# A change to a kernel

A Trainium2 kernel in raw Bass. Each change is traced through the code before it is run; then its result is given, and at the end why.

## The inputs

From the reference program:

~~~python
kernel_name = 'mk_decoder_postln_d1_seqx_r8_951b7f'
~~~

The reference program's inputs, by name, type and shape:

~~~text
x: float32 [32, 64, 256]
ctx_512: float32 [32, 64, 64]
L0_attn_Wq: float32 [256, 256]
L0_attn_Wk: float32 [256, 256]
L0_attn_Wv: float32 [256, 256]
L0_attn_Wg: float32 [256, 256]
L0_attn_Wp: float32 [256, 256]
L0_xattn_Wq: float32 [2048, 256]
L0_xattn_w_kc_q: float32 [16, 128, 192]
L0_xattn_w_kc_kv: float32 [16, 128, 64]
L0_xattn_W_qr: float32 [16, 192, 64]
L0_xattn_W_kr: float32 [16, 64, 64]
L0_xattn_Wo: float32 [256, 2048]
L0_ffn_gate_weight: float32 [32, 256]
L0_ffn_gate_up_proj: float32 [32, 192, 256]
L0_ffn_down_proj: float32 [32, 256, 96]
L0_ffn_layer_alpha: float32 []
~~~

## The kernel

This version passes the check below. Parts that the changes do not touch are left out, as marked.

~~~python
from contextlib import ExitStack
import numpy as np
import concourse.bass as bass
from concourse import mybir
F32 = mybir.dt.float32
F32R = mybir.dt.float32r
I32 = mybir.dt.int32
ALU = mybir.AluOpType
ACT = mybir.ActivationFunctionType
AX = mybir.AxisListType.X
P = 128
D = 256
KC = D // P
SEQ = 64
TOKENS = 32 * SEQ
TILES = 4
BT = TILES * P
BLOCKS = TOKENS // BT
SEQS = BT // SEQ
PAIRS = 8
DC = 64
DQ = 192
HALF = DQ // 2
EXPERTS = 32
INTER = 96
TOPK = 8
TAU = 0.05
GROUP = 4
ROWS = GROUP * INTER // P
SHARE = INTER // ROWS
GROUPS = EXPERTS // GROUP
GW = GROUP * INTER
LN_EPS = 1e-5
RMS_EPS = float(np.finfo(np.float32).eps)
RSQRT_SEED = 1597463007.0
def build(nc, a, out, c_dram):
    ctx = ExitStack()
    sb = lambda stack, name, shape, dt=F32: stack.enter_context(nc.sbuf_tensor(name, shape, dt))
    sem = lambda name: ctx.enter_context(nc.semaphore(name))
# ... lines 40 to 70 left out
    alpha = sb(att, "alpha", [P, 1])
    small = sb(att, "small", [P, 160])
    stats = sb(att, "stats", [P, TILES, 6])
    rt = sb(att, "rt", [P, 4, TILES, EXPERTS])
    top = sb(att, "top", [P, TILES, TOPK])
    rs = sb(att, "rs", [P, 8, TILES])
    ss = small[:, 0:4]
    nt = small[:, 12:24].rearrange("p (k t) -> p k t", t=4)
    mv = small[:, 4:12].rearrange("p (t c) -> p t c", c=2)
    mx = small[:, 24:56].rearrange("p (k h) -> p k h", h=16)
    sm = small[:, 56:88].rearrange("p (k h) -> p k h", h=16)
    neg = small[:, 88:89]
    qT, kT, gT = qkgv[:, 0:2], qkgv[:, 2:4], qkgv[:, 4:6]
    v = qkgv[:, 6:8].rearrange("p a (t d) -> p (a t) d", d=D)
    e = prod[:, 0:4, :].rearrange("p (k a) n -> p k (a n)", k=2)
    flat = roped[:, :, :, :].rearrange("p a b n -> p (a b n)")
    at = flat[:, 0:2048].rearrange("p (k r s) -> p k r s", k=2, s=P)
    ct = flat[:, 2048:3072].rearrange("p (r s) -> p r s", s=P)
    raw_wq = lq[:, :, :].rearrange("p r n -> p (r n)").rearrange("p (h c) -> p h c", h=16)
    raw_kcq = flat.rearrange("p (h q) -> p h q", h=16)
    x2f = x2T_all[:, :, :].rearrange("p c n -> p (c n)")
    l_qr = x2f[:, 0:3072].rearrange("p (r t n) -> p r t n", r=PAIRS, t=3)
    r_kr = x2f[:, 3072:4096].rearrange("p (r n) -> p r n", r=PAIRS)
    raw_wo = x2f.rearrange("p (h n) -> p h n", h=16)
    raw_kv = prod[:, 0:2, :].rearrange("p a n -> p (a n)").rearrange("p (h d) -> p h d", h=16)
    raw_w = [prod[:, i, :].rearrange("p (c n) -> p c n", n=D) for i in range(2, 6)]
    att.close()
    ffn = ExitStack()
# ... lines 99 to 109 left out
    h_lo = sb(ffn, "h_lo", [P, 3, BT], F32R)
    res = sb(ffn, "res", [P, BLOCKS, TILES, D])
    fst = sb(ffn, "fst", [P, TILES, 6])
    fsm = sb(ffn, "fsm", [P, 24])
    fscale = sb(ffn, "fscale", [P, BLOCKS, 2, TILES])
    fmv = fsm[:, 0:8].rearrange("p (t c) -> p t c", c=2)
    fnt = fsm[:, 8:20].rearrange("p (k t) -> p k t", t=4)
    ffn.close()
    acc = x2T_all
    GU = KC * 2 * GW
    def gate_up(w, kc, gu, j):
        o = (kc * 2 + gu) * GW + j * P
        return w[:, o:o + P]
    def down(w, j, m):
        o = GU + j * D + m * P
        return w[:, o:o + P]
    ps = ctx.enter_context(nc.psum_tensor("ps", [P, 8, 512], F32))
    bank = lambda i: ps[:, i, :]
    LOGITS = ps[:, 7, KC * P:KC * P + TILES * EXPERTS]
    LAST_LOGITS = ps[:, 4, 0:TILES * EXPERTS]
    s_ident, s_tables = sem("ident_loaded"), sem("tables_loaded")
    s_const, s_raw0, s_raw1, s_raw2, s_raw3 = map(sem, ("const_loaded", "raw_w_loaded", "raw_a_loaded", "raw_m_loaded", "raw_u_loaded"))
    s_whi, s_wlo = sem("w_hi_ready"), sem("w_lo_ready")
    s_zero = sem("zeros_ready")
    s_aps, s_ahi, s_alo = sem("a_in_psum"), sem("a_hi_ready"), sem("a_lo_ready")
    s_mps, s_m = sem("m_in_psum"), sem("m_ready")
    s_ups, s_u = sem("u_in_psum"), sem("u_ready")
    s_xb, s_xbfree = sem("x_loaded"), sem("x_buffer_free")
    s_kv, s_kvfree = sem("kv_loaded"), sem("kv_buffer_free")
    s_ss = sem("square_sums_ready")
    s_xn = sem("xn_ready")
# ... lines 141 to 164 left out
    s_fload = [sem("even_expert_weights_loaded"), sem("odd_expert_weights_loaded")]
    s_fhi, s_flo = sem("expert_weights_hi"), sem("expert_weights_lo")
    s_ctp, s_cT, s_cdram = sem("cT_in_psum"), sem("cT_ready"), sem("cT_stored")
    s_cb = [[sem(f"routing_rows_{w}_{n}_loaded") for n in range(BLOCKS)] for w in range(2)]
    s_yhi, s_ylo = sem("y_hi_ready"), sem("y_lo_ready")
    s_g, s_up = sem("gate_in_psum"), sem("up_in_psum")
    s_sg, s_su, s_hc = sem("silu_ready"), sem("silu_up_ready"), sem("hidden_ready")
    s_hhi, s_hlo = sem("hidden_hi_ready"), sem("hidden_lo_ready")
    s_d, s_acc = sem("down_step_done"), sem("accumulated")
    s_ft, s_scale, s_res, s_out = sem("ffn_out_in_psum"), sem("final_scale_ready"), sem("result_ready"), sem("result_stored")
    class Own:
        def __init__(self, eng, s):
            self.eng, self.s, self.n = eng, s, 0
        def step(self, ins):
            ins.then_inc(self.s, 1)
            self.n += 1
            return self.n
        def need(self, n=None):
            self.eng.wait_ge(self.s, self.n if n is None else n)
        def restart(self):
            self.need()
            self.eng.sem_clear(self.s)
            self.n = 0
    def split_matmuls(pe, dst, l_hi, l_lo, r_hi, r_lo, first, last, check=False):
        pe.matmul(dst, l_hi, r_hi, start=first, stop=False, skip_group_check=check)
        pe.matmul(dst, l_hi, r_lo, start=False, stop=False, skip_group_check=check)
        return pe.matmul(dst, l_lo, r_hi, start=False, stop=last, skip_group_check=check)
    def rsqrt(dve, own, value, y, t):
        own.need()
        own.step(dve.tensor_scalar(y.bitcast(I32), value.bitcast(I32), -0.5, RSQRT_SEED, ALU.mult, ALU.add))
        for _ in range(4):
            own.need()
            own.step(dve.tensor_tensor(t, y, y, ALU.mult))
            own.need()
            own.step(dve.scalar_tensor_tensor(out=t, in0=t, scalar=-0.5, in1=value, op0=ALU.mult, op1=ALU.mult))
            own.need()
            own.step(dve.scalar_tensor_tensor(out=y, in0=t, scalar=1.5, in1=y, op0=ALU.add, op1=ALU.mult))
    STEPS = 2 * BLOCKS * ROWS
    NB = 2 * BLOCKS
    def place(k):
        return k // (BLOCKS * ROWS) % 2, k // ROWS % BLOCKS, k % ROWS
    cols = lambda n: slice(n * BT, (n + 1) * BT)
    def over_groups(eng, body):
        body(0, True, False)
        with eng.Fori(0, GROUPS // 2 - 2) as i:
            body(i + 1, False, False)
        body(GROUPS // 2 - 1, False, True)
    C_BANKS = (6, 7, 5, 4)
    def turn_c(pe, n):
        if n == LAST:
            pe.wait_ge(s_c, BLOCKS)
        else:
            pe.wait_ge(s_kept, 32 * LAST + 1)
        for t in range(TILES):
            src = rt[:, 3, t, :] if n == LAST else c_all[:, TILES * n + t, :]
            mm = pe.transpose(ps[0:EXPERTS, C_BANKS[n], t * P:(t + 1) * P], src, ident[:])
        mm.then_inc(s_ctp, 1)
    def cT_out(act, n):
        act.wait_ge(s_q, 24 * BLOCKS)
        act.wait_ge(s_ctp, n + 1)
        act.activation(cT[0:EXPERTS, cols(n)], ps[0:EXPERTS, C_BANKS[n], :], ACT.Copy).then_inc(s_cT, 1)
    def y_hi_out(act, n):
        src = x2T[:] if n == LAST else x2T_all[:, :, cols(n)]
        if n == LAST:
            act.wait_ge(s_x2T, 4 * BLOCKS)
        else:
            act.wait_ge(s_q, 24 * BLOCKS)
            act.wait_ge(s_kept, 32 * LAST + 1)
        act.activation(y_hi[:, :, cols(n)], src, ACT.Copy).then_inc(s_yhi, 1)
    def y_lo_out(pool, n):
        src = x2T[:] if n == LAST else x2T_all[:, :, cols(n)]
        pool.wait_ge(s_yhi, n + 1)
        pool.tensor_tensor(y_lo[:, :, cols(n)], src, y_hi[:, :, cols(n)].bitcast(F32), ALU.subtract).then_inc(s_ylo, 1)
    def f_hi_out(act, w, part):
        s = slice(part * 768, (part + 1) * 768)
        act.activation(f_hi[:, w, s], f_raw[:, w, s], ACT.Copy).then_inc(s_fhi, 1)
    def f_lo_out(pool, w, g):
        pool.wait_ge(s_fhi, g * 3 + 3)
        pool.tensor_tensor(f_lo[:, w], f_raw[:, w], f_hi[:, w].bitcast(F32), ALU.subtract).then_inc(s_flo, 1)
    def h_lo_out(eng, done, k, used=True):
        eng.wait_ge(s_hhi, done + 1)
        if used:
            eng.wait_ge(s_d, done - 2)
        if eng is nc.gpsimd and k == POOL_STEP:
            eng.wait_ge(s_hlo, done)
        eng.tensor_tensor(h_lo[:, k % 3], hc[:, k % 2], h_hi[:, k % 3].bitcast(F32), ALU.subtract).then_inc(s_hlo, 1)
    TURN_C = 7
    X2_STEP, LOGITS_STEP, ROUTE_STEPS = 0, 1, (2, 4, 5)
    FINAL_BANKS = (4, 4, 0, 2)
    POOL_STEP = 17
    FINAL_STEP = 19
    def ffn_scalar(act, x2T_out):
        def body(it, first, last):
            base = it * STEPS
            def hi(k):
                act.wait_ge(s_hc, base + k + 1)
                if not first or k >= 3:
                    act.wait_ge(s_d, base + k - 2)
                act.activation(h_hi[:, k % 3], hc[:, k % 2], ACT.Copy).then_inc(s_hhi, 1)
            for k in range(STEPS):
                act.wait_ge(s_g, base + k + 1)
                if not first or k >= 2:
                    act.wait_ge(s_su, base + k - 1)
                act.activation(sg[:, k % 2], bank(2 * (k % 2)), ACT.Silu).then_inc(s_sg, 1)
                if not first or k >= 1:
                    hi(k - 1)
                if first and k == X2_STEP:
                    x2T_out(LAST, 2, 7)
                    x2T_out(LAST, 3, 5)
                if first and k == LOGITS_STEP:
                    act.wait_ge(s_lsub, BLOCKS)
                    act.activation(rt[:, 1], rt[:, 0], ACT.Exp).then_inc(s_lexp, 1)
                if first and k == 3:
                    y_hi_out(act, LAST)
                if first and k == TURN_C:
                    cT_out(act, LAST)
                if 4 <= k < 7:
                    if k == 4:
                        act.wait_ge(s_fload[1], it * 32 + 32)
                    f_hi_out(act, 1, k - 4)
                if 14 <= k < 17 and not last:
                    if k == 14:
                        act.wait_ge(s_fload[0], it * 32 + 64)
                        act.wait_ge(s_d, base + STEPS // 2)
                    f_hi_out(act, 0, k - 14)
                if last and k == FINAL_STEP + 3:
                    final_apply(0)
            if last:
                hi(STEPS - 1)
                final_apply(1)
                final_apply(2)
                final_apply(3)
        def final_apply(n):
            f = FINAL_BANKS[n]
            y = ps[:, f:f + 2, :].rearrange("p k (t d) -> p (k t) d", d=D)
            act.wait_ge(s_scale, n + 1)
            for t in range(TILES):
                act.activation(res[:, n, t], y[:, t], ACT.Identity, bias=fscale[:, n, 1, t:t + 1],
                               scale=fscale[:, n, 0, t:t + 1]).then_inc(s_res, 1)
        over_groups(act, body)
    def ffn_pool(pool):
        y_lo_out(pool, LAST)
        def body(it, first, last):
            f_lo_out(pool, 1, 2 * it + 1)
            if not last:
                f_lo_out(pool, 0, 2 * it + 2)
            else:
                for k in range(POOL_STEP, STEPS):
                    h_lo_out(pool, it * STEPS + k, k)
        over_groups(pool, body)
    def ffn_sync(sp, keep_x2):
        def load(w, g):
            sp.dma_start(f_raw[:, w, 0:GU], a["L0_ffn_gate_up_proj"][g]).then_inc(s_fload[w], 16)
            sp.dma_start(f_raw[:, w, GU:], a["L0_ffn_down_proj"][g]).then_inc(s_fload[w], 16)
        def load_c(w, g, n):
            rows = c_dram[g, :, cols(n)].unsqueeze(1).broadcast_to((GROUP, SHARE, BT))
            sp.dma_start(cb[:, w, cols(n)], rows).then_inc(s_cb[w][n], 16)
        def store_c(n):
            sp.wait_ge(s_cT, n + 1)
            sp.dma_start(c_dram.rearrange("g e t -> (g e) t")[:, cols(n)], cT[0:EXPERTS, cols(n)]).then_inc(s_cdram, 16)
            sp.wait_ge(s_cdram, 16 * n + 16)
            load_c(0, 0, n)
            load_c(1, 1, n)
# ... lines 328 to 336 left out
        with sp.Fori(0, GROUPS // 2 - 1) as it:
            for w in range(2):
                sp.wait_ge(s_flo, 2 * it + w + 1)
                load(w, 2 * it + w + 2)
            for w in range(2):
                for n in range(BLOCKS):
                    sp.wait_ge(s_hc, it * STEPS + w * (STEPS // 2) + ROWS * (n + 1))
                    load_c(w, 2 * it + w + 2, n)
        for n in range(BLOCKS):
            sp.wait_ge(s_res, TILES * (n + 1))
            sp.dma_start(out[n], res[:, n]).then_inc(s_out, 16)
        sp.wait_ge(s_out, 16 * BLOCKS)
    def ffn_vector(dve, own, shift_logits, route):
        dve.sem_inc(s_acc, 1)
        def final_norm(n, part):
            f = FINAL_BANKS[n]
            y = ps[:, f:f + 2, :].rearrange("p k (t d) -> p (k t) d", d=D)
            own.need()
            if part == 0:
                dve.wait_ge(s_ft, n + 1)
                for t in range(TILES):
                    own.step(dve.bn_stats(fst[:, t, :], y[:, t]))
            else:
                for t in range(TILES):
                    own.step(dve.bn_aggr(fmv[:, t, :], fst[:, t, :]))
                own.need()
                own.step(dve.tensor_scalar(fnt[:, 0], fmv[:, :, 1], LN_EPS, None, ALU.add))
                rsqrt(dve, own, fnt[:, 0], fscale[:, n, 0], fnt[:, 2])
                own.need()
                dve.scalar_tensor_tensor(out=fscale[:, n, 1], in0=fmv[:, :, 0], scalar=-1.0, in1=fscale[:, n, 0],
                                         op0=ALU.mult, op1=ALU.mult).then_inc(s_scale, 1)
                dve.wait_ge(s_scale, n + 1)
        def body(it, first, last):
            base = it * STEPS
            def lo(k):
                h_lo_out(dve, base + k, k, not first or k >= 3)
            def accumulate(nb):
                n = nb % BLOCKS
                if first and nb == LAST:
                    dve.wait_ge(s_kept, 32 * LAST + 17)
                dve.wait_ge(s_d, base + ROWS * (nb + 1))
                dve.wait_ge(s_acc, it * NB + nb + 1)
                dve.tensor_tensor(acc[:, :, cols(n)], acc[:, :, cols(n)], ps[:, 6:8, :], ALU.add).then_inc(s_acc, 1)
            for k in range(STEPS):
                if (k - 5) % ROWS == 0 and (not first or k >= 5):
                    accumulate((k - 5) // ROWS)
                w, n, j = place(k)
                dve.wait_ge(s_sg, base + k + 1)
                dve.wait_ge(s_up, base + k + 1)
                dve.tensor_tensor(su[:, k % 2], sg[:, k % 2], bank(2 * (k % 2) + 1), ALU.mult).then_inc(s_su, 1)
                if j == 0:
                    dve.wait_ge(s_cb[w][n], it * 16 + 16)
                if last and k >= POOL_STEP + 2:
                    dve.wait_ge(s_hlo, base + k - 1)
                dve.wait_ge(s_su, base + k + 1)
                dve.tensor_tensor(hc[:, k % 2], su[:, k % 2], cb[:, w, cols(n)], ALU.mult).then_inc(s_hc, 1)
                if (not first or k >= 1) and not (last and k > POOL_STEP):
                    lo(k - 1)
                if first and k == LOGITS_STEP:
                    shift_logits(LAST, LAST_LOGITS)
                if first and k in ROUTE_STEPS:
                    route(LAST, ROUTE_STEPS.index(k))
                if last and k in (FINAL_STEP + 1, FINAL_STEP + 2):
                    final_norm(0, k - FINAL_STEP - 1)
                if last and k == FINAL_STEP + 4:
                    final_norm(1, 0)
            if last:
                final_norm(1, 1)
                final_norm(2, 0)
                final_norm(2, 1)
                accumulate(NB - 1)
                final_norm(3, 0)
                final_norm(3, 1)
        over_groups(dve, body)
    def ffn_tensor(pe, turn_x2, logits):
        def body(it, first, last):
            base = it * STEPS
            def up(k):
                w, n, j = place(k)
                f = 2 * (k % 2)
                if k % (STEPS // 2) == 0:
                    pe.wait_ge(s_fhi, 3 * (2 * it + w) + 3)
                    pe.wait_ge(s_flo, 2 * it + w + 1)
# ... lines 420 to 423 left out
                if first and k == 1:
                    pe.wait_ge(s_at, 4 * BLOCKS)
                if not first or k >= 2:
                    pe.wait_ge(s_su, base + k - 1)
                for gu, s in ((0, s_g), (1, s_up)):
# ... lines 429 to 432 left out
            def dn(k):
                w, n, j = place(k)
                pe.wait_ge(s_hlo, base + k + 1)
                if first and k == 0:
                    pe.wait_ge(s_r2, 4 * BLOCKS)
                    pe.wait_ge(s_x2T, 4 * BLOCKS)
                if j == 0:
                    pe.wait_ge(s_acc, it * NB + k // ROWS + 1)
                for m in range(KC):
                    mm = split_matmuls(pe, bank(6 + m), down(f_hi[:, w], j, m), down(f_lo[:, w], j, m),
                                       h_hi[:, k % 3], h_lo[:, k % 3], j == 0, j == ROWS - 1)
                mm.then_inc(s_d, 1)
            def turn_out(n):
                pe.wait_ge(s_acc, GROUPS * BLOCKS - BLOCKS + n + 2)
                if n == 1:
                    pe.wait_ge(s_res, TILES)
                if n >= 2:
                    pe.wait_ge(s_su, GROUPS * BLOCKS * ROWS + n - LAST)
# ... lines 451 to 481 left out
    LAST = BLOCKS - 1
    def over_blocks(eng, linear, pairs, cross):
        linear(0)
        pairs(0, False, True)
        with eng.Fori(0, LAST - 1) as b:
            cross(b, True)
            pairs(b + 1, True, True)
        cross(LAST - 1, True)
        pairs(LAST, True, False)
        cross(LAST, False)
    @block.sync
    def _(sp):
        def load_x(b):
            sp.dma_start(xb[:], a["x"][b]).then_inc(s_xb, 16)
        def load_kv(b):
            for h in range(2):
                sp.dma_start(kv[64 * h:64 * h + 64, :, :], a["ctx_512"][b]).then_inc(s_kv, 16)
        load_x(0)
        sp.dma_start(ident[:], a["ident"]).then_inc(s_ident, 16)
        for i, name in enumerate(("L0_attn_Wq", "L0_attn_Wk", "L0_attn_Wv", "L0_attn_Wg")):
            sp.dma_start(raw_w[i], a[name]).then_inc(s_raw0, 16)
        qr, kr = a["L0_xattn_W_qr"], a["L0_xattn_W_kr"]
        sp.wait_ge(s_zero, 1)
        for dst, src in (
            (l_qr[0:64, :, 0, 0:96], qr[:, :, 0, 0:96]), (l_qr[0:64, :, 1, 0:96], qr[:, :, 0, 96:192]),
            (l_qr[64:128, :, 0, 96:128], qr[:, :, 1, 0:32]), (l_qr[64:128, :, 1, 96:128], qr[:, :, 1, 96:128]),
            (l_qr[64:128, :, 2, 0:64], qr[:, :, 1, 32:96]), (l_qr[64:128, :, 2, 64:128], qr[:, :, 1, 128:192]),
            (r_kr[0:64, :, 0:64], kr[:, :, 0, :]), (r_kr[64:128, :, 64:128], kr[:, :, 1, :]),
        ):
            sp.dma_start(dst, src).then_inc(s_raw2, 16)
        for dst, name in ((mask[:], "mask"), (ropek[:], "ropek"), (wp[:], "L0_attn_Wp")):
            sp.dma_start(dst, a[name]).then_inc(s_const, 16)
        load_kv(0)
        sp.dma_start(raw_kcq, a["L0_xattn_w_kc_q"]).then_inc(s_raw1, 16)
        sp.dma_start(raw_wq, a["L0_xattn_Wq"]).then_inc(s_raw1, 16)
        sp.wait_ge(s_wlo, 4)
        sp.dma_start(raw_kv, a["L0_xattn_w_kc_kv"]).then_inc(s_raw3, 16)
        for dst, name in ((ropeq[:], "ropeq"), (rev_index[:], "rev_index"), (gate_w[:], "L0_ffn_gate_weight")):
            sp.dma_start(dst, a[name]).then_inc(s_tables, 16)
        sp.dma_start(alpha[:], a["L0_ffn_layer_alpha"].broadcast_to((P, 1))).then_inc(s_tables, 16)
        sp.wait_ge(s_mps, PAIRS)
        sp.dma_start(raw_wo, a["L0_xattn_Wo"]).then_inc(s_raw3, 16)
        def keep_x2(b):
            sp.wait_ge(s_x2T, 4 * b + 4)
            sp.dma_start(x2T_all[:, :, bass.ts(b, BT)], x2T[:]).then_inc(s_kept, 16)
        def keep_c(b):
            sp.wait_ge(s_c, b + 1)
            sp.dma_start(c_all[:, bass.ts(b, TILES), :], rt[:, 3, :, :]).then_inc(s_kept, 16)
        def next_kv(b):
            sp.wait_ge(s_bd, 2 * b + 2)
            load_kv(b + 1)
        def next_x(b):
            sp.wait_ge(s_r1, 2 * b + 2)
            load_x(b + 1)
# ... lines 536 to 546 left out
    def _(pool):
        pool.memset(x2f, 0.0).then_inc(s_zero, 1)
        pool.memset(bd[:, :, :], 0.0).then_inc(s_zero, 1)
        pool.wait_ge(s_const, 3 * 16)
        pool.wait_ge(s_zero, 2)
        cosk = ropek[:, 0, :].unsqueeze(1).broadcast_to((P, SEQS, DC))
        def rope_kv(b):
            pool.wait_ge(s_kv, 32 * b + 32)
            for lo, src in ((0, 32), (32, 0)):
                sink = ropek[:, 1, lo:lo + 32].unsqueeze(1).broadcast_to((P, SEQS, 32))
                pool.tensor_tensor(kt[:, :, lo:lo + 32], kv[:, :, src:src + 32], sink, ALU.mult).then_inc(s_kprod, 1)
            pool.wait_ge(s_kprod, 3 * b + 2)
            pool.tensor_tensor(kv[:], kv[:], cosk, ALU.mult).then_inc(s_kprod, 1)
        def diagonal(b):
            pool.wait_ge(s_kprod, 3 * b + 3)
            for h in range(2):
                r = slice(64 * h, 64 * h + 64)
                if h:
                    pool.wait_ge(s_bd, 2 * b + 1)
                pool.tensor_tensor(bd[r, :, 64 * h:64 * h + 64], kv[r], kt[r], ALU.add).then_inc(s_bd, 1)
            pool.wait_ge(s_bd, 2 * b + 2)
        def linear(b):
            rope_kv(b)
            diagonal(b)
        def pairs(b, later, following):
            if later:
                pool.wait_ge(s_uo, 4 * b)
            for p in range(PAIRS):
                for k in range(3):
                    pool.wait_ge(s_rp, 24 * b + 3 * p + k + 1)
                    if p >= 2 and k == 0:
                        pool.wait_ge(s_qr, 8 * b + p - 1)
                    pool.tensor_tensor(roped[:, p % 2, k], prod[:, 2 * k], prod[:, 2 * k + 1], ALU.add)\
                        .then_inc(s_rope, 1)
        def cross(b, following):
            if following:
                rope_kv(b + 1)
                pool.wait_ge(s_seqfree, b + 1)
                diagonal(b + 1)
            else:
                for n in range(LAST):
                    y_lo_out(pool, n)
                    if n == 0:
                        f_lo_out(pool, 0, 0)
# ... lines 591 to 593 left out
    def _(act):
        def squares(b):
            act.wait_ge(s_xb, 16 * b + 16)
            for t in range(TILES):
                act.activation(xn[:, t], xb[:, t], ACT.Square, accum_out=ss[:, t:t + 1]).then_inc(s_ss, 1)
        def xT_hi_out(b, m, s_in, s_done):
            act.wait_ge(s_in, 2 * b + m + 1)
            act.activation(xT_hi[:, m], bank((6, 7)[m]), ACT.Copy).then_inc(s_done, 1)
        def tanh(b, i):
            act.wait_ge(s_pj, 8 * b + i + 1)
            act.activation(qkgv[:, (0, 1, 2, 3, 6, 7, 4, 5)[i]], bank(6 + i % 2), ACT.Tanh, scale=0.5).then_inc(s_th, 1)
        def x2T_out(b, t, f):
            act.wait_ge(s_x2t, 4 * b + t + 1)
            if t == 0:
                act.wait_ge(s_kept, 32 * b + 1)
            act.activation(x2T[:, :, t * P:(t + 1) * P],
                           ps[:, f, 0:KC * P].rearrange("p (c s) -> p c s", c=KC), ACT.Copy).then_inc(s_x2T, 1)
        def bdT_out(b, i):
            act.wait_ge(s_bdt, 2 * b + i + 1)
            act.activation(bdT[:, 4 * i:4 * i + 4, :].rearrange("p s n -> p (s n)"), bank(6 + i), ACT.Copy)\
                .then_inc(s_bdT, 1)
        def a_hi_out(k):
            p, kc = k // KC, k % KC
            act.wait_ge(s_aps, k + 1)
            act.activation(a_hi[:, kc, p, :], ps[:, k % 4, 0:384], ACT.Copy).then_inc(s_ahi, 1)
        def linear(b):
            squares(b)
            act.wait_ge(s_raw0, 64)
            for i in range(4):
                act.activation(w_hi[:, i], raw_w[i], ACT.Copy).then_inc(s_whi, 1)
            xT_hi_out(b, 0, s_xt, s_xthi)
            xT_hi_out(b, 1, s_xt, s_xthi)
            tanh(b, 0)
            tanh(b, 1)
            for p in range(PAIRS):
                act.wait_ge(s_mps, p + 1)
                act.activation(m_w[:, p, :], ps[:, 4 + p % 2, 0:384], ACT.Copy).then_inc(s_m, 1)
            for i in range(2, 8):
                tanh(b, i)
            for k in range(12):
                a_hi_out(k)
            for p in range(PAIRS):
                act.wait_ge(s_ups, p + 1)
                act.activation(u_w[:, p, :], ps[:, 4 + p % 2, 0:D], ACT.Copy).then_inc(s_u, 1)
            xT_hi_out(b, 0, s_x1t, s_x1hi)
            xT_hi_out(b, 1, s_x1t, s_x1hi)
            for k in range(12, 16):
                a_hi_out(k)
            bdT_out(b, 0)
            bdT_out(b, 1)
        def pairs(b, later, following):
            act.wait_ge(s_x1, 4 * b + 4)
            if later:
                x2T_out(b - 1, 2, 6)
            else:
                act.activation(x1[:], xn[:], ACT.Copy).then_inc(s_x1c, 1)
            for p in range(PAIRS):
# ... lines 651 to 662 left out
            def expo(t):
                for i in range(2):
                    w = e[:, t % 2, i * 512:(i + 1) * 512]
                    act.wait_ge(s_sub, 8 * b + 2 * t + i + 1)
                    act.activation(w, w, ACT.Exp).then_inc(s_exp, 1)
            def turned(t):
                act.wait_ge(s_tp, 4 * b + t + 1)
                act.activation(at[:, t % 2], ps[:, 2:4, :].rearrange("p k (r s) -> p (k r) s", s=P), ACT.Copy)\
                    .then_inc(s_at, 1)
            def context(t):
                for h in range(2):
                    act.wait_ge(s_av, 8 * b + 2 * t + h + 1)
                    act.activation(ct[:, :, 64 * h:64 * h + 64], bank(4 + h).rearrange("p (r s) -> p r s", s=SEQ),
                                   ACT.Copy).then_inc(s_ct, 1)
# ... lines 677 to 733 left out
    def _(dve):
        own = Own(dve, s_own_v)
        bc = lambda x, n: x.unsqueeze(2).broadcast_to((P, x.shape[1], n))
        def norm_rows(src, t0, n, s_done):
            for t in range(t0, t0 + n):
                own.step(dve.bn_stats(stats[:, t, :], src[:, t]))
            own.need()
            for t in range(t0, t0 + n):
                own.step(dve.bn_aggr(mv[:, t, :], stats[:, t, :]))
            own.need()
            val, y, w = (nt[:, k, t0:t0 + n] for k in range(3))
            own.step(dve.tensor_scalar(val, mv[:, t0:t0 + n, 1], LN_EPS, None, ALU.add))
            rsqrt(dve, own, val, y, w)
            own.need()
            for t in range(t0, t0 + n):
                dve.tensor_scalar(src[:, t], src[:, t], mv[:, t, 0:1], nt[:, 1, t:t + 1], ALU.subtract, ALU.mult)\
                    .then_inc(s_done, 1)
        def rms(b):
            dve.wait_ge(s_ss, 4 * b + 4)
            own.need()
            own.step(dve.tensor_scalar(nt[:, 0], ss, 1.0 / D, RMS_EPS, ALU.mult, ALU.add))
            rsqrt(dve, own, nt[:, 0], nt[:, 1], nt[:, 2])
            own.need()
            for t in range(TILES):
                dve.tensor_scalar(xn[:, t], xb[:, t], nt[:, 1, t:t + 1], None, ALU.mult).then_inc(s_xn, 1)
        def xT_lo_out(b, m, s_in, s_done):
            dve.wait_ge(s_in, 2 * b + m + 1)
            dve.tensor_tensor(xT_lo[:, m], bank(6 + m), xT_hi[:, m].bitcast(F32), ALU.subtract).then_inc(s_done, 1)
        def silu(b, i):
            dve.wait_ge(s_th, 8 * b + i + 1)
            dst = qkgv[:, (0, 1, 2, 3, 6, 7)[i]]
            dve.scalar_tensor_tensor(out=dst, in0=dst, scalar=1.0, in1=bank(6 + i % 2), op0=ALU.add, op1=ALU.mult)\
                .then_inc(s_pa, 1)
        def masked(b):
            dve.wait_ge(s_st, b + 1)
            dve.tensor_tensor(st[:].rearrange("p (t n) -> p t n", n=P), bank(6).rearrange("p (t n) -> p t n", n=P),
                              mask[:].unsqueeze(1).broadcast_to((P, TILES, P)), ALU.mult).then_inc(s_sm, 1)
        def gated(b, m):
            dve.wait_ge(s_ot, 2 * b + m + 1)
            dve.scalar_tensor_tensor(out=gT[:, m], in0=gT[:, m], scalar=1.0, in1=bank((7, 6)[m]),
                                     op0=ALU.add, op1=ALU.mult).then_inc(s_og, 1)
        def residual1(b, i):
            dve.wait_ge(s_y, 2 * b + i + 1)
            dve.scalar_tensor_tensor(
                out=xn[:, 2 * i:2 * i + 2], in0=bank(7 - i).rearrange("p (t n) -> p t n", n=D), scalar=1.0 / 16,
                in1=xb[:, 2 * i:2 * i + 2], op0=ALU.mult, op1=ALU.add).then_inc(s_r1, 1)
        def norm1(b):
            dve.wait_ge(s_r1, 2 * b + 2)
            own.need()
            norm_rows(xn, 0, TILES, s_x1)
        def a_lo_out(k):
            p, kc = k // KC, k % KC
            dve.wait_ge(s_ahi, k + 1)
            dve.tensor_tensor(a_lo[:, kc, p, :], ps[:, k % 4, 0:384], a_hi[:, kc, p, :].bitcast(F32), ALU.subtract)\
                .then_inc(s_alo, 1)
        def linear(b):
            rms(b)
            dve.wait_ge(s_raw0, 64)
            for i in range(4):
                dve.wait_ge(s_whi, i + 1)
                dve.tensor_tensor(w_lo[:, i], raw_w[i], w_hi[:, i].bitcast(F32), ALU.subtract).then_inc(s_wlo, 1)
            xT_lo_out(b, 0, s_xthi, s_xtlo)
            xT_lo_out(b, 1, s_xthi, s_xtlo)
            for i in range(6):
                silu(b, i)
            for k in range(4):
                a_lo_out(k)
            dve.wait_ge(s_const, 3 * 16)
            masked(b)
            for k in range(4, 8):
                a_lo_out(k)
            gated(b, 0)
            gated(b, 1)
            for k in range(8, 12):
                a_lo_out(k)
            residual1(b, 0)
            residual1(b, 1)
            norm1(b)
            xT_lo_out(b, 0, s_x1hi, s_x1lo)
            xT_lo_out(b, 1, s_x1hi, s_x1lo)
            for k in range(12, 16):
                a_lo_out(k)
            dve.wait_ge(s_tables, 4 * 16)
            own.step(dve.tensor_scalar(neg, alpha[:], 0.0, None, ALU.is_lt))
            own.restart()
        t64 = lambda ap: ap.rearrange("p (s n) -> p s n", n=SEQ)
        def times(dst, src, table, r=slice(0, P), o=slice(0, P)):
            return dve.tensor_tensor(
                t64(prod[o, dst, :]), t64(ps[r, src, :]),
                ropeq[r, table, :].unsqueeze(1).broadcast_to((r.stop - r.start, SEQS, SEQ)), ALU.mult)
# ... lines 824 to 863 left out
        def normalise(b, t):
            for i in range(2):
                dve.wait_ge(s_exp, 8 * b + 2 * t + i + 1)
                w = heads(e[:, t % 2, i * 512:(i + 1) * 512])
                own.need()
                own.step(dve.tensor_reduce(sm[:, 0, 8 * i:8 * i + 8], w, AX, ALU.add))
                own.need()
                own.step(dve.reciprocal(sm[:, 1, 8 * i:8 * i + 8], sm[:, 0, 8 * i:8 * i + 8]))
                own.need()
                dve.tensor_tensor(w, w, bc(sm[:, 1, 8 * i:8 * i + 8], SEQ), ALU.mult).then_inc(s_nrm, 1)
        def residual2(b, t, f):
            dve.wait_ge(s_uo, 4 * b + t + 1)
            if t == 0:
                dve.wait_ge(s_x1c, b + 1)
            dve.tensor_tensor(x1[:, t], ps[:, f, 0:D], x1[:, t], ALU.add).then_inc(s_r2, 1)
        def norm2(b, t):
            dve.wait_ge(s_r2, 4 * b + t + 1)
            own.need()
            norm_rows(x1, t, 1, s_x2)
# ... lines 883 to 885 left out
        def tt(o, x, y, op):
            own.need()
            own.step(dve.tensor_tensor(o, x, y, op))
        def red(o, x, op):
            own.need()
            own.step(dve.tensor_reduce(o, x, AX, op))
        def shift_logits(b, place):
            lg = place.rearrange("p (t x) -> p t x", x=EXPERTS)
            dve.wait_ge(s_lg, b + 1)
            red(row(0), lg, ALU.max)
            own.need()
            dve.tensor_tensor(r0, lg, rb(0), ALU.subtract).then_inc(s_lsub, 1)
        def route(b, part):
            if part == 0:
# ... lines 900 to 931 left out
            else:
# ... lines 933 to 944 left out
                dve.wait_ge(s_kept, 32 * b + 1)
                dve.tensor_tensor(r3, r2, rb(2), ALU.mult).then_inc(s_c, 1)
        def cross(b, following):
            n = b + 1
# ... lines 949 to 1000 left out
    def _(pe):
        def turn_x(b, m, s_in, s_done):
            for t in range(TILES):
                pe.wait_ge(s_in, 4 * b + t + 1)
                mm = pe.transpose(ps[:, 6 + m, t * P:(t + 1) * P], xn[:, t, m * P:(m + 1) * P], ident[:])
            mm.then_inc(s_done, 1)
        def projection(b, i):
            w, m = (0, 1, 2, 3)[i // 2], i % 2
            if i == 0:
                pe.wait_ge(s_xtlo, 2 * b + 2)
            if i >= 2:
                pe.wait_ge(s_pa, 6 * b + i - 1)
            if w == 2:
                for t in (2 * m, 2 * m + 1):
                    s = slice(t * P, (t + 1) * P)
                    for kc in range(KC):
                        mm = split_matmuls(pe, ps[:, 6 + m, (t % 2) * D:(t % 2 + 1) * D], xT_hi[:, kc, s],
                                           xT_lo[:, kc, s], w_hi[:, w, kc, :], w_lo[:, w, kc, :],
                                           kc == 0, kc == KC - 1)
            else:
                s = slice(m * P, (m + 1) * P)
                for kc in range(KC):
                    mm = split_matmuls(pe, bank(6 + m), w_hi[:, w, kc, s], w_lo[:, w, kc, s], xT_hi[:, kc, :],
                                       xT_lo[:, kc, :], kc == 0, kc == KC - 1)
            mm.then_inc(s_pj, 1)
        def self_scores(b):
            pe.wait_ge(s_th, 8 * b + 7)
            for t in range(TILES):
                s = slice(t * P, (t + 1) * P)
                for kc in range(KC):
                    mm = pe.matmul(ps[:, 6, s], kT[:, kc, s], qT[:, kc, s], start=kc == 0, stop=kc == KC - 1)
            mm.then_inc(s_st, 1)
        def self_context(b, m):
            if m == 0:
                pe.wait_ge(s_th, 8 * b + 8)
                pe.wait_ge(s_pa, 6 * b + 6)
                pe.wait_ge(s_sm, b + 1)
            for t in range(TILES):
                s = slice(t * P, (t + 1) * P)
                mm = pe.matmul(ps[:, 7 - m, s], v[:, t, m * P:(m + 1) * P], st[:, s], start=True, stop=True)
            mm.then_inc(s_ot, 1)
        def attn_out(b, i):
            pe.wait_ge(s_og, 2 * b + 2)
            for t in (2 * i, 2 * i + 1):
                for kc in range(KC):
                    mm = pe.matmul(ps[:, 7 - i, (t % 2) * D:(t % 2 + 1) * D], gT[:, kc, t * P:(t + 1) * P],
                                   wp[:, kc, :], start=kc == 0, stop=kc == KC - 1)
            mm.then_inc(s_y, 1)
        def turn_kv(b, i):
            pe.wait_ge(s_bd, 2 * b + 2)
            pe.wait_ge(s_x1lo, 2 * b + i + 1)
            for q in range(4 * i, 4 * i + 4):
                mm = pe.transpose(ps[:, 6 + i, (q % 4) * P:(q % 4 + 1) * P], bd[:, q, :], ident[:])
            mm.then_inc(s_bdt, 1)
        def fold_m():
            pe.wait_ge(s_raw2, 8 * 16)
            for p in range(PAIRS):
                if p >= 2:
                    pe.wait_ge(s_m, p - 1)
                for t in range(3):
                    mm = pe.matmul(ps[:, 4 + p % 2, t * P:(t + 1) * P], l_qr[:, p, t, :], r_kr[:, p, :],
                                   start=True, stop=True)
                mm.then_inc(s_mps, 1)
        def fold_a(k0, k1):
            pe.wait_ge(s_raw1, 32)
            for k in range(k0, k1):
                p, kc = k // KC, k % KC
                if k >= 4:
                    pe.wait_ge(s_alo, k - 3)
                o = ps[:, k % 4, 0:384]
                l = [raw_wq[:, 2 * p + h, kc * P:(kc + 1) * P] for h in range(2)]
                w0 = raw_kcq[:, 2 * p, :].rearrange("p (g q) -> p g q", g=2)
                w1 = raw_kcq[:, 2 * p + 1, :].rearrange("p (g q) -> p g q", g=2)
                ab = o[:, 0:256].rearrange("p (g q) -> p g q", g=2)
                pe.matmul(ab[:, :, 0:96], l[0], w0, start=True, stop=True)
                pe.matmul(ab[:, :, 96:128], l[1], w1[:, :, 0:32], start=True, stop=True)
                pe.matmul(o[:, 256:384].rearrange("p (g q) -> p g q", g=2), l[1], w1[:, :, 32:96],
                          start=True, stop=True).then_inc(s_aps, 1)
        def fold_u():
            pe.wait_ge(s_raw3, 32)
            pe.wait_ge(s_m, PAIRS)
            for p in range(PAIRS):
                if p >= 2:
                    pe.wait_ge(s_u, p - 1)
                for h in range(2):
                    mm = pe.matmul(ps[64 * h:64 * h + 64, 4 + p % 2, 0:D], raw_kv[:, 2 * p + h, :],
                                   raw_wo[:, 2 * p + h, :], start=True, stop=True)
                mm.then_inc(s_ups, 1)
        def turn_x2(b, t, f):
            pe.wait_ge(s_x2, 4 * b + t + 1)
            for m in range(KC):
                mm = pe.transpose(ps[:, f, m * P:(m + 1) * P], x1[:, t, m * P:(m + 1) * P], ident[:])
            mm.then_inc(s_x2t, 1)
        def logits(b, place):
            pe.wait_ge(s_x2T, 4 * b + 4)
            for t in range(TILES):
                for kc in range(KC):
                    mm = pe.matmul(place[:, t * EXPERTS:(t + 1) * EXPERTS], x2T[:, kc, t * P:(t + 1) * P],
                                   gate_w[:, kc, :], start=kc == 0, stop=kc == KC - 1)
            mm.then_inc(s_lg, 1)
        def linear(b):
            pe.wait_ge(s_ident, 16)
            turn_x(b, 0, s_xn, s_xt)
            turn_x(b, 1, s_xn, s_xt)
            pe.wait_ge(s_wlo, 4)
            projection(b, 0)
            projection(b, 1)
            fold_m()
            for i in range(2, 8):
                projection(b, i)
            fold_a(0, 4)
            self_scores(b)
            fold_a(4, 8)
            self_context(b, 0)
            self_context(b, 1)
            fold_a(8, 12)
            pe.wait_ge(s_const, 3 * 16)
            attn_out(b, 0)
            attn_out(b, 1)
            fold_u()
            turn_x(b, 0, s_x1, s_x1t)
            turn_x(b, 1, s_x1, s_x1t)
            fold_a(12, 16)
            turn_kv(b, 0)
            turn_kv(b, 1)
            pe.wait_ge(s_u, PAIRS)
            pe.wait_ge(s_alo, PAIRS * KC)
            pe.wait_ge(s_tables, 4 * 16)
            pe.sem_inc(s_kept, 1)
# ... lines 1130 to 1181 left out
            def turn(t):
                for p in range(PAIRS):
                    if p % 4 == 0:
                        pe.wait_ge(s_nrm, 8 * b + 2 * t + p // 4 + 1)
                    mm = pe.transpose(ps[:, 2 + p // 4, (p % 4) * P:(p % 4 + 1) * P], e[:, t % 2, p * P:(p + 1) * P],
                                      ident[:])
                mm.then_inc(s_tp, 1)
# ... lines 1189 to 1201 left out
            def project(t):
                f = 4 if following else 6
                pe.wait_ge(s_ct, 8 * b + 2 * t + 2)
                if not following and t >= 1:
                    pe.wait_ge(s_r2, 4 * b + t)
                for p in range(PAIRS):
                    mm = pe.matmul(ps[:, f, 0:D], ct[:, p, :], u_w[:, p, :], start=p == 0, stop=p == PAIRS - 1)
                mm.then_inc(s_uo, 1)
            def xout(t):
                if following:
                    pe.wait_ge(s_ct, 8 * b + 6)
                if t >= 1:
                    pe.wait_ge(s_x2T, 4 * b + t)
                turn_x2(b, t, 5 if following else 7)
# ... lines 1216 to 1284 left out
def _constants():
# ... lines 1286 to 1289 left out
    def table(dim):
        inv = (f(1.0) / np.power(f(10000.0), np.arange(0, dim, 2, dtype=f) / f(dim))).astype(f)
        ang = np.repeat(np.arange(SEQ, dtype=f)[:, None] * inv[None, :], 2, axis=1)
        return np.sin(ang).astype(f), np.cos(ang).astype(f)
# ... lines 1294 to 1302 left out
    c["ropek"] = np.ascontiguousarray(np.tile(np.stack([cos, sin], axis=1), (2, 1, 1))).astype(f)
    c["rev_index"] = np.tile(np.arange(EXPERTS, 0, -1, dtype=f)[None], (P, 1))
    return c
def kernel(**inputs):
# ... lines 1307 to 1329 left out
    aps = {n: nc.dram_tensor("in_" + n, v.shape, mybir.dt.from_np(v.dtype), kind="ExternalInput").ap()
           for n, v in arrays.items()}
    out = nc.dram_tensor("out", (BLOCKS, P, TILES, D), F32, kind="ExternalOutput").ap()
    c_dram = nc.dram_tensor("routing", (GROUPS, GROUP, TOKENS), F32).ap()
# ... lines 1334 to 1337 left out
~~~

## The check

Each version is built for the chip and then run in the instruction-level simulator with its race detector on. The run must end, and the outputs must be finite and agree with the reference within bounds. A version can fail by a data race, a semaphore race, a deadlock, NaN or inf, wrong values, a read of memory that it has not written, or a refusal by the build. The simulator fills memory that was never written with NaN and refuses most reads of bytes that still belong to an earlier tile.

## Change 1, to the kernel above

~~~diff
--- before.py
+++ after.py
@@ -128,7 +128,8 @@
     LOGITS = ps[:, 7, KC * P:KC * P + TILES * EXPERTS]
     LAST_LOGITS = ps[:, 4, 0:TILES * EXPERTS]
     s_ident, s_tables = sem("ident_loaded"), sem("tables_loaded")
-    s_const, s_raw0, s_raw1, s_raw2, s_raw3 = map(sem, ("const_loaded", "raw_w_loaded", "raw_a_loaded", "raw_m_loaded", "raw_u_loaded"))
+    s_raw0 = [sem(f"raw_w{c}_loaded") for c in "qkvg"]
+    s_const, s_raw1, s_raw2, s_raw3 = map(sem, ("const_loaded", "raw_a_loaded", "raw_m_loaded", "raw_u_loaded"))
     s_whi, s_wlo = sem("w_hi_ready"), sem("w_lo_ready")
     s_zero = sem("zeros_ready")
     s_aps, s_ahi, s_alo = sem("a_in_psum"), sem("a_hi_ready"), sem("a_lo_ready")
@@ -253,6 +254,9 @@
     FINAL_BANKS = (4, 4, 0, 2)
     POOL_STEP = 17
     FINAL_STEP = 19
+    def final_sum(n):
+        f = FINAL_BANKS[n]
+        return ps[:, f:f + 2, :].rearrange("p k (t d) -> p (k t) d", d=D)
     def ffn_scalar(act, x2T_out):
         def body(it, first, last):
             base = it * STEPS
@@ -295,10 +299,9 @@
                 final_apply(2)
                 final_apply(3)
         def final_apply(n):
-            f = FINAL_BANKS[n]
-            y = ps[:, f:f + 2, :].rearrange("p k (t d) -> p (k t) d", d=D)
+            y = final_sum(n)
             act.wait_ge(s_scale, n + 1)
-            for t in range(TILES):
+            for t in range(2 if n == LAST else TILES):
                 act.activation(res[:, n, t], y[:, t], ACT.Identity, bias=fscale[:, n, 1, t:t + 1],
                                scale=fscale[:, n, 0, t:t + 1]).then_inc(s_res, 1)
         over_groups(act, body)
@@ -349,8 +352,7 @@
     def ffn_vector(dve, own, shift_logits, route):
         dve.sem_inc(s_acc, 1)
         def final_norm(n, part):
-            f = FINAL_BANKS[n]
-            y = ps[:, f:f + 2, :].rearrange("p k (t d) -> p (k t) d", d=D)
+            y = final_sum(n)
             own.need()
             if part == 0:
                 dve.wait_ge(s_ft, n + 1)
@@ -403,10 +405,14 @@
             if last:
                 final_norm(1, 1)
                 final_norm(2, 0)
+                accumulate(NB - 1)
                 final_norm(2, 1)
-                accumulate(NB - 1)
                 final_norm(3, 0)
                 final_norm(3, 1)
+                y = final_sum(LAST)
+                for t in (2, 3):
+                    dve.tensor_scalar(res[:, LAST, t], y[:, t], fmv[:, t, 0:1], fscale[:, LAST, 0, t:t + 1],
+                                      ALU.subtract, ALU.mult).then_inc(s_res, 1)
         over_groups(dve, body)
     def ffn_tensor(pe, turn_x2, logits):
         def body(it, first, last):
@@ -499,7 +505,7 @@
         load_x(0)
         sp.dma_start(ident[:], a["ident"]).then_inc(s_ident, 16)
         for i, name in enumerate(("L0_attn_Wq", "L0_attn_Wk", "L0_attn_Wv", "L0_attn_Wg")):
-            sp.dma_start(raw_w[i], a[name]).then_inc(s_raw0, 16)
+            sp.dma_start(raw_w[i], a[name]).then_inc(s_raw0[i], 16)
         qr, kr = a["L0_xattn_W_qr"], a["L0_xattn_W_kr"]
         sp.wait_ge(s_zero, 1)
         for dst, src in (
@@ -618,11 +624,14 @@
             act.activation(a_hi[:, kc, p, :], ps[:, k % 4, 0:384], ACT.Copy).then_inc(s_ahi, 1)
         def linear(b):
             squares(b)
-            act.wait_ge(s_raw0, 64)
-            for i in range(4):
+            def w_hi_out(i):
+                act.wait_ge(s_raw0[i], 16)
                 act.activation(w_hi[:, i], raw_w[i], ACT.Copy).then_inc(s_whi, 1)
+            w_hi_out(0)
             xT_hi_out(b, 0, s_xt, s_xthi)
             xT_hi_out(b, 1, s_xt, s_xthi)
+            for i in range(1, 4):
+                w_hi_out(i)
             tanh(b, 0)
             tanh(b, 1)
             for p in range(PAIRS):
@@ -788,12 +797,14 @@
                 .then_inc(s_alo, 1)
         def linear(b):
             rms(b)
-            dve.wait_ge(s_raw0, 64)
-            for i in range(4):
+            def w_lo_out(i):
                 dve.wait_ge(s_whi, i + 1)
                 dve.tensor_tensor(w_lo[:, i], raw_w[i], w_hi[:, i].bitcast(F32), ALU.subtract).then_inc(s_wlo, 1)
+            w_lo_out(0)
             xT_lo_out(b, 0, s_xthi, s_xtlo)
             xT_lo_out(b, 1, s_xthi, s_xtlo)
+            for i in range(1, 4):
+                w_lo_out(i)
             for i in range(6):
                 silu(b, i)
             for k in range(4):
@@ -1102,10 +1113,11 @@
             pe.wait_ge(s_ident, 16)
             turn_x(b, 0, s_xn, s_xt)
             turn_x(b, 1, s_xn, s_xt)
-            pe.wait_ge(s_wlo, 4)
+            pe.wait_ge(s_wlo, 1)
             projection(b, 0)
             projection(b, 1)
             fold_m()
+            pe.wait_ge(s_wlo, 4)
             for i in range(2, 8):
                 projection(b, i)
             fold_a(0, 4)
~~~

### Trace

**Step 1. The hunks in order.**
- H1: `s_raw0` becomes a list of four semaphores, one per weight.
- H2: `final_sum(n)` is a helper returning the two-bank PSUM view at `FINAL_BANKS[n]`.
- H3: `final_apply` on ACT covers t = 0, 1 only when n is LAST; it touches `res`, `s_res`.
- H4: `final_norm` uses the helper.
- H5: on DVE, `accumulate(NB - 1)` moves ahead of `final_norm(2, 1)`. Two DVE `tensor_scalar` ops now write `res[:, LAST, 2..3]` and increment `s_res`.
- H6: SP weight loads increment `s_raw0[i]`.
- H7: ACT does `w_hi_out(0)`, both xT outputs, then `w_hi_out(1..3)`.
- H8: DVE does the same with `w_lo`, and its `s_raw0` wait goes.
- H9: PE waits `s_wlo` 1 before projections 0 and 1, and 4 after `fold_m`.

**Step 2. H1 and H6, semaphores.** Do names or counts collide? The new names are `raw_wq_loaded`, `raw_wk_loaded`, `raw_wv_loaded`, `raw_wg_loaded`, and none is printed elsewhere. Each gets one DMA of 16, and `act.wait_ge(s_raw0[i], 16)` is the full count for that one DMA. The Trainium skill's DMA page ("DMA: Bandwidth & Descriptors") says only the full 16 means the data landed, and that holds here. The count grows by three against the 256 on the core, of which some are reserved. Every printed use of `s_raw0` is converted.

**Step 3. H8, the removed DVE wait.** Who orders `w_lo[:, i]`'s read of `raw_w[i]` after the load? ACT waits `s_raw0[i]`, executes the copy and increments `s_whi`. DVE waits `s_whi >= i + 1`. ACT increments for i = 0, 1, 2, 3 in that order, so the value i + 1 means copy i completed, and the load is before it. The order is transitive.

**Step 4. H7 to H9, is there a cycle?**
- ACT: squares, w_hi 0, then `s_xt` 1 and 2.
- PE: `turn_x` needs `s_ident` and `s_xn`. `s_xn` comes from DVE `rms`, which needs `s_ss` from squares.
- DVE: rms, w_lo 0 (`s_whi` 1), xT_lo 0 and 1 (`s_xthi` 1, 2), then w_lo 1 to 3 (`s_whi` 2 to 4).
- ACT reaches w_hi 1 to 3 before `tanh(b, 0)`, so it needs no projection for them.
- PE projection 0 needs `s_wlo` 1 and `s_xtlo` 2, both available.
- `fold_m` needs `s_raw2` 128, loaded by SP before its `s_wlo` 4 wait. At p = 2 it needs `s_m` 1 from ACT, after tanh 0 and 1, which need `s_pj` 1 and 2. Those were issued before `fold_m`.

The chain has no cycle.

**Step 5. H9, what projections 0 and 1 read.** With i = 0, 1 the weight index is `(0, 1, 2, 3)[i // 2]` = 0, so only `w_hi[:, 0]` and `w_lo[:, 0]` are read, and `s_wlo` 1 covers both. Projection 2 is the first reader of weight 1, behind `pe.wait_ge(s_wlo, 4)`. Banks 6 and 7 are free once `s_xtlo` is 2, because both lo subtractions follow the hi copies. `fold_m` reads `l_qr` and `r_kr` in `x2f` and writes banks 4 and 5. None of that is weight data in `prod`. SP's load of `raw_kv` still sits behind `s_wlo` 4, which now comes later. This part holds.

**Step 6. H5, the moved accumulate.** Can `accumulate(31 mod 8 = 7)` stall? It waits `s_d` base + 24, which needs `dn(23)` on PE, fed by `s_hlo` from Pool and `s_hhi` from ACT's `hi(STEPS - 1)`. That call precedes `final_apply(1)`, so it does not need `s_scale` 3. The preceding `final_norm(2, 0)` already preceded the accumulate in the old order. `fst` is kept between parts (2, 0) and (2, 1), since accumulate writes only `acc`. The PE sequence around `turn_out` is partly left out. Nothing printed makes a wait on `s_scale` 3 there.

**Step 7. H5, operands and banks of the new ops.** `FINAL_BANKS[3]` is 2, so `final_sum(3)` spans banks 2 and 3. With D = 256, t = 0, 1 lie in bank 2 and t = 2, 3 in bank 3. ACT reads bank 2 and DVE reads bank 3, so concurrent reads do not collide under the bank × quadrant rule of the Trainium skill's PSUM page. The scalars are [P, 1] fp32. `fmv` was written by `bn_aggr` and followed by `own.need()`. `fscale[:, 3, 0]` was written by rsqrt and also followed by `own.need()`. (y − mean)·rs equals ACT's scale and bias form. The two engines write disjoint t of `res`. Values are right.

**Step 8. H3 and H5, the count of `s_res`.** Before, only ACT incremented it, 4 per n in order, so 4, 8, 12, 16 identified blocks. Now ACT adds 4 + 4 + 4 + 2 = 14 and DVE adds 2. SP's waits are `s_res >= TILES * (n + 1)`: 4, 8, 12, 16. The last needs all 16 and is sound. What of n = 2, value 12? It means block 2 is complete only if the DVE pair cannot arrive before ACT's twelfth increment.

Which line would order DVE's pair after ACT's `final_apply(2)`? DVE before it: `final_norm(2, 1)` increments `s_scale` to 3 and waits only its own increment. `final_norm(3, 0)` waits `s_ft` 4, which is PE's `turn_out(3)`. That has `s_acc` 32 − 4 + 3 + 2 = 33 (a DVE count) and `s_su` 96 + 0 (a DVE count). The `s_res` wait is only `if n == 1: pe.wait_ge(s_res, TILES)`, covering block 0. Blocks 2 and 3 use banks 0–1 and 2–3, disjoint from banks 4–5 of block 1, so no bank reuse brings in ACT's reads. `final_norm(3, 1)` waits on own and `s_scale` 4, again DVE's. The new `tensor_scalar` ops carry no wait.

A schedule: ACT has finished block 1 (8) and t = 0, 1 of block 2 (10). DVE finishes block 3's norm and its two ops (12). SP passes the wait for n = 2 and stores `res[:, 2]` while t = 2, 3 are unwritten. Even 8 can be met by 6 from ACT and 2 from DVE.

**Step 9. Does timing rescue it?** The DVE work between `s_scale` 3 and its increments is two norm parts with more than a dozen dependent ops, longer than ACT's four activations, so values would likely be right in a run. Timing is not an order, though. Two engines increment one semaphore with no order between the DVE increments and the waits at 8 and 12. By contrast, the shared `s_hlo` has a handover: Pool at `POOL_STEP` executes `eng.wait_ge(s_hlo, done)`, and DVE never increments it after that step. `s_res` has no such handover on any printed line. Part of `turn_out` is left out; its printed waits do not include one.

**Step 10. Weighing.** The start-up changes, the moved accumulate and the split by bank close. The remaining fault is the wait on `s_res` 12 (and 8), which different increments can meet. The missing order exists on every schedule, though wrong data would need an unusual one. With the race detector on, the forecast is a semaphore race at SP's output waits, with a data race on `res` as the nearby alternative label.

Verdict before the run: it fails with a semaphore race (chance of passing: 8 in 100).

### Result

The version failed with a semaphore race.

~~~text
SemaphoreRace: DVE (I-4304) increments semaphore 200:result_ready from 12 to 13 and is not ordered after SP (I-278)'s wait for it >= 8, which can be met by Activation (I-1652) (incremented it to 5), Activation (I-1653) (incremented it to 6), Activation (I-1654) (incremented it to 7), Activation (I-1655) (incremented it to 8) and also by Activation (I-1652) (incremented it to 5), Activation (I-1653) (incremented it to 6), Activation (I-1654) (incremented it to 7) and this update: on hardware the wait may pass after either.
~~~

## Trying a fix

Step 8 found this: the message's DVE increment, 12 to 13, is ordered after neither SP's wait for 8 nor Activation's increments to 5, 6, 7 and 8. One DVE wait for `TILES * LAST` puts both DVE increments after the twelve that the partial waits count.

~~~diff
--- before.py
+++ after.py
@@ -411,4 +411,5 @@
                 final_norm(3, 1)
                 y = final_sum(LAST)
+                dve.wait_ge(s_res, TILES * LAST)
                 for t in (2, 3):
                     dve.tensor_scalar(res[:, LAST, t], y[:, t], fmv[:, t, 0:1], fscale[:, LAST, 0, t:t + 1],
~~~

Only Activation can supply the first 12 counts, so the waits for 4, 8 and 12 have one set of increments each, and 16 still needs 14 plus 2. The new wait could deadlock only if `final_apply(2)` needed later DVE work; it needs `s_scale` 3, which DVE has already given. No semaphore is added. A fault hidden behind the first message, perhaps in left-out lines, is the remaining risk, and it looks small. Chance of passing: 92 in 100.

The patched version passed the check.

The pass confirms that the added `dve.wait_ge(s_res, TILES * LAST)` removes the race; the patched version was not run on a chip. It cures the fault with more order than the data needs: the DVE pair may no longer overlap ACT's `final_apply(2)`, though it may still overlap `final_apply(3)`. A second semaphore for the pair, awaited by SP before the last store, would keep that overlap if SP's last wait on `s_res` were also lowered from 16 to 14, the count that Activation alone supplies. No run tested a hunk alone.

## Why change 1 failed

The rule comes from the message: a counted wait must not be open to different increments that nothing orders. Before the change one engine made all the increments in program order, so each threshold named a finished block. Its words "on hardware the wait may pass after either" make the hazard real on a chip: SP could store block 1 before its last tile is written. That needs ACT to lag a long DVE chain (not run).

The trace in hindsight. The forecast of a semaphore race was right, and step 8 decided it. It put the wait at 12 first and the one at 8 second; the message names 8. The recounts hold: `s_acc` 33, `s_su` 96, `accumulate` waiting on base + 24. The patched version leaves the start-up changes and the moved `accumulate` as they were and passes with them, but the pass does not by itself prove steps 2 to 7. Steps 6 and 8 rested partly on the left-out part of `turn_out`; the message settles that it holds no ordering for the wait at 8.

To carry over. When part of a job moves to a second engine, check every intermediate threshold on the shared completion semaphore, not just the final total: either order the new engine's increments after those waits, or after the increments they count, or give it its own semaphore.
